# A change to a kernel

A Trainium2 kernel in raw Bass. Each change is traced through the code before it is run; then its result is given, and at the end why.

## The inputs

From the reference program:

~~~python
kernel_name = 'mk_adj_ffn_d1_adj_r2_904bc1'
~~~

The reference program's inputs, by name, type and shape:

~~~text
x: float32 [128, 128, 128]
adj: bool [128, 128, 128]
L0_gnn_W: float32 [128, 128]
L0_gnn_att_src: float32 [1, 4, 1, 32]
L0_gnn_att_dst: float32 [1, 4, 1, 32]
L0_ffn_ln1_w: float32 [128]
L0_ffn_ln2_w: float32 [128]
L0_ffn_wq: float32 [128, 128]
L0_ffn_wk: float32 [64, 128]
L0_ffn_wv: float32 [64, 128]
L0_ffn_wo: float32 [128, 128]
L0_ffn_router_w: float32 [8, 128]
L0_ffn_w1: float32 [8, 341, 128]
L0_ffn_w2: float32 [8, 128, 341]
L0_ffn_w3: float32 [8, 341, 128]
~~~

## The kernel

This version passes the check below. Parts that the changes do not touch are left out, as marked.

~~~python
from contextlib import ExitStack
import numpy as np
import concourse.bass as bass
from concourse import mybir
from concourse.alu_op_type import AluOpType as ALU
F32 = mybir.dt.float32
BF16 = mybir.dt.bfloat16
U8 = mybir.dt.uint8
U32 = mybir.dt.uint32
I32 = mybir.dt.int32
ACT = mybir.ActivationFunctionType
# ... lines 12 to 22 stand in the diff
NT = 2 * B + NE
TOK = B * L
# ... lines 25 to 27 left out
NW = NT // RING
NSMALL = 3 * NE + 1 + 2 * GB
# ... lines 30 to 49 stand in the diff
    small[:, 0:NE] = np.arange(NE)
    small[:, NE:2 * NE] = region
    small[:, 2 * NE] = p
    token = p[:, None] + np.arange(GB)[None] * L
    small[:, 3 * NE + 1:NSMALL] = np.tile(token - GB * L, (1, 2))
    small[:, NSMALL:NSMALL + GB * NE] = (token[:, :, None] + region).reshape(128, -1)
    small[:, NSMALL + GB * NE:] = np.tile(region - L, GB)
    e = np.arange(NE, dtype=np.float32)
    queue = np.zeros((128, 9 + NE * NE + NT16 * NE), np.float32)
# ... lines 59 to 68 stand in the diff
        def sb(name, shape, dt=F32):
            return ctx.enter_context(nc.sbuf_tensor(name, shape, dt))
        def sem(name):
            return ctx.enter_context(nc.semaphore(name))
        def two(name, shape, dt=F32):
            return [sb(f"{name}{i}", shape, dt) for i in range(2)]
# ... lines 75 to 78 left out
        ident = sb("ident", [128, 128])
        identb = sb("identb", [128, 128], BF16)
        tmp_f = sb("tmp_f", [128, 2, 128])
# ... lines 82 to 88 stand in the diff
        expno, region0, partno = small[:, 0:NE], small[:, NE:2 * NE], small[:, 2 * NE:2 * NE + 1]
        queue = sb("queue", [128, 9 + NE * NE + NT16 * NE])
        upto = queue[:, 9:9 + NE * NE].rearrange("p (a b) -> p a b", a=NE)
        tileno = queue[:, 9 + NE * NE:].rearrange("p (j e) -> p j e", e=NE)
        ln1c = sb("ln1c", [C, 1])
        ln2c = sb("ln2c", [C, 1])
        half = sb("half", [128, 2, GB])
        w_oc = sb("w_oc", [C, C])
# ... lines 97 to 104 stand in the diff
        w3_s = sb("w3_s", [C, NE, HID])
        w2_s = sb("w2_s", [128, NE, 3, C])
        xs = two("xs", [L, GB, C])
        adj8 = two("adj8", [L, GB, L], U8)
        mask = sb("mask", [L, GB, L], BF16)
# ... lines 110 to 131 stand in the diff
        fT, bs = sb("fT", [C, GB, L]), two("bs", [L, GB, C])
        lg, mx8, ix8 = sb("lg", [L, GB, NE]), sb("mx8", [L, GB, 8]), sb("ix8", [L, GB, 8], U32)
# ... lines 134 to 155 left out
        xT, sg, hu, hsT = two("xT", [C, 128]), two("sg", [128, HID]), two("hu", [128, HID]), two("hsT", [128, 3, 128])
        hg, ln2h = two("hg", [128, HID]), sb("ln2h", [C, 1])
        bank = [ctx.enter_context(nc.psum_tensor(f"bank{i}", [128, 512], F32)) for i in range(8)]
# ... lines 159 to 167 stand in the diff
        zs turn_dve turn_pool turn_pe turn_sp""".split()
        names += [f"{n}{r}" for n in ("xq",) for r in range(RING)]
# ... lines 170 to 178 stand in the diff
            def body(g, p, on):
                shifted = {"M": steps(g + 1, 1 - p), "B": steps(g - 1, 1 - p)}
                now = steps(g, p)
                for step in ORDER:
# ... lines 183 to 199 left out
            body(NG, 0, "ATE")
# ... lines 201 to 207 stand in the diff
        def nth_last(w, r):
# ... lines 209 to 212 left out
        def _(sp):
# ... lines 214 to 221 stand in the diff
            sp.dma_start(rout[:, 0:NE], router).then_inc(S["ld_c"], 16)
            for h in range(NH):
                sp.dma_start(att[h * HD:(h + 1) * HD, h:h + 1], att_src[h]).then_inc(S["ld_c"], 16)
                sp.dma_start(att[h * HD:(h + 1) * HD, NH + h:NH + h + 1], att_dst[h]).then_inc(S["ld_c"], 16)
            assert len(loads) + 1 + 2 * NH == NCONST
            def steps(g, p):
# ... lines 228 to 234 stand in the diff
                    if isinstance(n, int) and n == 1:
                        sp.dma_start(w1_s[:], w1).then_inc(S["ld_w"], 16)
                        sp.dma_start(w3_s[:], w3).then_inc(S["ld_w"], 16)
                        for c, (o, m) in enumerate(HC):
                            sp.dma_start(w2_s[0:m, :, c, :], w2[:, o:o + m, :].rearrange("e p c -> p e c")).then_inc(S["ld_w"], 16)
# ... lines 240 to 243 left out
                def load_tile(r):
# ... lines 245 to 256 left out
                    if is_last(w):
                        n = nth_last(w, r)
                        row = sp.value_load(rowi[0:1, n:n + 1], min_val=0, max_val=(NE * REGION - 1) * L)
                        src = routed[bass.ds(row, L), :]
                    else:
                        tile = sp.value_load(tri[p][0:1, r:r + 1], min_val=0, max_val=NE * REGION - 1)
                        src = by_tile[bass.ds(tile, 1)].rearrange("a p c -> p (a c)")
# ... lines 264 to 266 left out
                return {"nx": nx, "f": f, "l": load_tile}
            phase1(sp, steps)
            sp.wait_ge(S["bst0"], 16 * (NG // 2))
            sp.wait_ge(S["bst1"], 16 * (NG // 2))
            sp.wait_ge(S["zs"], 16 * NT)
        @block.gpsimd
        def _(pool):
# ... lines 274 to 288 stand in the diff
                    n, q = g + 1, 1 - p
                    pool.wait_ge(S[f"al{q}"], (n - q) * 8 + 16)
                    if late(n, 1):
                        pool.wait_ge(S["P_ps"], 4 * n)
                    pool.sem_inc(S["turn_pool"], 1)
                    pool.tensor_scalar(mask[:], adj8[q][:], BIG, -BIG, ALU.mult, ALU.add).then_inc(S["mask"], 1)
# ... lines 295 to 297 left out
                    pool.tensor_tensor(rstd[:], ve_g[:], half[:, 0, :], ALU.pow).then_inc(S["rstd"], 1)
                def na():
# ... lines 300 to 302 left out
                    pool.tensor_tensor(rr[:], va[:], half[:], ALU.pow).then_inc(S["norm_a"], 1)
                def ms_():
# ... lines 305 to 308 left out
                    pool.tensor_tensor(r3[:], ve_t[:], half[:, 0, :], ALU.pow).then_inc(S["r3"], 1)
                    if late(t, 2):
# ... lines 311 to 322 stand in the diff
                        pool.wait_ge(S["fx1"], t + 1)
                        pool.sem_inc(S["turn_pool"], 1)
                    pool.indirect_dma_start(routed, bass.IndirectOffsetOnAxis(slot[p][:, i:i + 1], 0),
                                            fx[i // GB][p][:, i % GB, :], None).then_inc(S[f"sc{p}"], 16)
# ... lines 327 to 332 left out
                def scatter(r):
# ... lines 334 to 342 left out
                    if late(k, 1):
# ... lines 344 to 360 stand in the diff
                        act.wait_ge(S["P_ps"], 4 * g)
                    act.activation(xnT[:].rearrange("c b l -> c (b l)"), g2[:], ACT.Copy).then_inc(S["xnT"], 1)
# ... lines 363 to 369 stand in the diff
                    if late(g, 1):
# ... lines 371 to 392 stand in the diff
                        act.wait_ge(S["ve_t"], t)
                        act.wait_ge(S["sq"], t)
                    for j in range(GB):
                        last = act.activation(sq[:, j, :], x2[:, j, :], ACT.Square, accum_out=ms[:, j:j + 1])
                    last.then_inc(S["sq"], 1)
                def f_():
# ... lines 399 to 404 left out
                    for j in range(GB):
                        last = act.activation(fx[1][p][:, j, 0:C], x2[:, j, :], ACT.Copy, scale=r3[:, j:j + 1])
                    last.then_inc(S["fx1"], 1)
                def lg_():
                    act.wait_ge(S["route"], ROUTE * t + 10)
                    act.activation(e8[:], d8[:], ACT.Exp).then_inc(S["e8"], 1)
                def exp1(j):
# ... lines 412 to 426 stand in the diff
                    if late(g, 1) or j >= 2:
                        act.wait_ge(S["pv1"], 4 * g + j - 1)
                    act.activation(pT1[j % 2][:].rearrange("c b l -> c (b l)"), g2[:], ACT.Copy).then_inc(S["pT1"], 1)
                def out2(j):
                    act.wait_ge(S["pT2_ps"], 4 * a + j + 1)
# ... lines 432 to 437 stand in the diff
                        act.activation(w1_s[:], w1_s[:], ACT.Copy, scale=ln2c[:]).then_inc(S["wscale"], 1)
                        act.activation(w3_s[:], w3_s[:], ACT.Copy, scale=ln2h[:]).then_inc(S["wscale"], 1)
                k8 = (g - 4) * RING
                def gate(r):
# ... lines 442 to 444 left out
                    act.activation(sg[r % 2][:], h1_p[:, 0:HID], ACT.Tanh, scale=0.5).then_inc(S["sg"], 1)
                def out_h(r):
                    act.wait_ge(S["htr"], k8 + r + 1)
                    if late(k8, 1) or r >= 2:
# ... lines 449 to 457 stand in the diff
        def _(dve):
            dve.wait_ge(S["ld_c"], 16 * NCONST)
# ... lines 460 to 466 left out
            dve.tensor_scalar(ln2h[:], ln2c[:], 0.5, None, ALU.mult)
            dve.memset(dend[:], 0.0)
# ... lines 469 to 481 stand in the diff
                def link(ins, last=True):
                    n_route[0] += 1
                    ins.then_inc(S["route"], 1)
                    if last:
                        dve.wait_ge(S["route"], ROUTE * t + n_route[0])
                def nx():
# ... lines 488 to 494 left out
                    for j in range(GB):
                        dve.wait_ge(S["st_g"], 4 * n + j + 1)
                        dve.sem_inc(S["turn_dve"], 1)
                        dve.bn_aggr(mv_g[:, j, :], st_g[:, j, :]).then_inc(S["mv_g"], 1)
# ... lines 499 to 505 stand in the diff
                    for j in range(GB):
                        dve.bn_stats(st_a[:, j, :], x1[pa][:, j, :]).then_inc(S["st_a"], 1)
                    for j in range(GB):
                        dve.wait_ge(S["st_a"], 4 * a + j + 1)
# ... lines 510 to 514 left out
                    dve.tensor_scalar(va[:, 1, :], v, 1.0 + EPS_RMS, EPS_RMS * EPS_LN, ALU.mult, ALU.add).then_inc(S["va"], 1)
                def xn_():
# ... lines 517 to 522 left out
                def hN_():
# ... lines 524 to 533 left out
                def wo_():
# ... lines 535 to 540 left out
                def ms_():
# ... lines 542 to 545 left out
                def f_():
                    dve.wait_ge(S["r3"], t + 1)
                    if late(t, 2):
                        dve.wait_ge(S[f"sc{p}"], 64 * (t - p))
# ... lines 550 to 588 stand in the diff
                        dve.wait_ge(S["e1"], 4 * g + j - 1)
                    u = ub[j % 2]
                    dve.scalar_tensor_tensor(out=u[:].rearrange("p h l -> p (h l)"), in0=tb[:].rearrange("p h l -> p (h l)"), scalar=0.2,
                                             in1=tb[:].rearrange("p h l -> p (h l)"), op0=ALU.mult, op1=ALU.max).then_inc(S["u"], 1)
# ... lines 593 to 595 left out
                    dve.tensor_reduce(nm1[:, j, :], u[:], AX.X, ALU.max, negate=True).then_inc(S["m1"], 1)
                def max2(j):
                    dve.wait_ge(S["s_ps"], 4 * a + j + 1)
                    if late(a, 1) and j == 0:
# ... lines 600 to 619 stand in the diff
                    dve.sem_inc(S["turn_dve"], 1)
                    for j in range(GB):
                        link(dve.max(mx8[:, j, :], lg[:, j, :]), j == GB - 1)
# ... lines 623 to 645 left out
                def route2():
# ... lines 647 to 688 left out
                def tab():
# ... lines 690 to 715 left out
                def out_x(r):
# ... lines 717 to 720 left out
                def gate(r):
# ... lines 722 to 726 left out
                def gated(r):
# ... lines 728 to 732 left out
                def weigh(r):
# ... lines 734 to 736 left out
                    if is_last(g - 4):
                        n = nth_last(g - 4, r)
# ... lines 739 to 753 stand in the diff
                return last
# ... lines 755 to 768 stand in the diff
                    if late(a, 1):
                        pe.wait_ge(S["y"], 4 * a)
                    flip(a1, hN).then_inc(S["hT_ps"], 1)
                def wo_():
                    pe.wait_ge(S["yT"], t + 1)
                    for j in range(GB):
                        last = pe.matmul(t2[:, j * C:(j + 1) * C], yT[:, j, :], wo_s[:], start=True, stop=True)
                    last.then_inc(S["wo_ps"], 1)
                def h_():
# ... lines 778 to 780 left out
                    w = NH * (HD + 1)
                    for j in range(GB):
# ... lines 783 to 806 stand in the diff
                        pe.wait_ge(S["hE"], 2 * g + 1)
                    else:
                        pe.wait_ge(S["t"], 4 * g + j)
                    ps = g0
                    pe.matmul(ps[:].rearrange("p (h l) -> p h l", h=NH), identb[:],
                              mask[:, j, :].unsqueeze(1).broadcast_to([L, NH, L]), start=True, stop=False)
                    for h in range(NH):
                        last = pe.matmul(ps[:, h * L:(h + 1) * L], wd[:, h, :], xnT[:, j, :], start=False, stop=h == NH - 1)
                    last.then_inc(S["P_ps"], 1)
                def score2(j):
                    if j == 0:
# ... lines 818 to 824 stand in the diff
                              causal[:].unsqueeze(1).broadcast_to([L, NH, L]), start=True, stop=False)
                    pe.matmul(a0[:], qT[:, j, :], kbd[:, j].rearrange("c h l -> c (h l)"), start=False, stop=True).then_inc(S["s_ps"], 1)
# ... lines 827 to 833 stand in the diff
                def probs2(j):
# ... lines 835 to 854 stand in the diff
                    flip(t2, fx[0][p]).then_inc(S["fT_ps"], 1)
                def lg_():
                    pe.wait_ge(S["fT"], t + 1)
                    for j in range(GB):
                        last = pe.matmul(t2[:, j * 128:(j + 1) * 128], fT[:, j, :], rout[:], start=True, stop=True)
                    last.then_inc(S["lg_ps"], 1)
                def rank():
                    pe.wait_ge(S["route"], ROUTE * t + 13)
                    for j in range(GB + 1):
                        o = t2[:, j * NE:(j + 1) * NE]
                        if j < GB:
                            last = pe.matmul(o, before[:], ohb[:, j, :], start=True, stop=j == 0)
                        for i in range(j):
                            last = pe.matmul(o, onesb[:], ohb[:, i, :], start=j == GB and i == 0, stop=i == j - 1)
# ... lines 869 to 895 left out
                def turn_h(r):
# ... lines 897 to 899 left out
                    for c, (o, n) in enumerate(HC):
                        last = pe.transpose(hs_p[0:n, c * 128:(c + 1) * 128], hu[r % 2][:, o:o + n], ident[:])
                    last.then_inc(S["htr"], 1)
                def down(r):
                    e = expert(r)
                    pe.wait_ge(S["hsT"], k8 + r + 1)
                    for c, (o, n) in enumerate(HC):
# ... lines 907 to 913 stand in the diff
def kernel(**inputs):
    import concourse.bacc as bacc
# ... lines 916 to 933 stand in the diff
    }
    arrays = {"in_" + k: np.ascontiguousarray(v) for k, v in arrays.items()}
    nc = bacc.Bacc("TRN2", target_bir_lowering=False, num_devices=1)
    args = [nc.dram_tensor(k, v.shape, mybir.dt.from_np(v.dtype), kind="ExternalInput").ap() for k, v in arrays.items()]
# ... lines 938 to 941 left out
~~~

## The check

Each version is built for the chip and then run in the instruction-level simulator with its race detector on. The run must end, and the outputs must be finite and agree with the reference within bounds. A version can fail by a data race, a semaphore race, a deadlock, NaN or inf, wrong values, a read of memory that it has not written, or a refusal by the build. The simulator fills memory that was never written with NaN and refuses most reads of bytes that still belong to an earlier tile.

## Change 1, to the kernel above

~~~diff
--- before.py
+++ after.py
@@ -12,11 +12,13 @@
 AX = mybir.AxisListType
 B, L, C = 128, 128, 128
 NH, HD = 4, 32
+NKV = NH // 2
+QK = (NH + NKV) * HD
+QKV = QK + NKV * HD
 NE, HID = 8, 341
 GB = 4
 NG = B // GB
-GW, HW = HD + 2, HD + 1
-SKEW = HD - 1
+GW = HD + 1
 HC = [(0, 128), (128, 128), (256, HID - 256)]
 ROW = C + 2
 REGION = B + 1
@@ -30,20 +32,19 @@
 SKIP = float(2 ** 20)
 EPS_LN, EPS_RMS, EPS_TOP = 1e-5, 1e-6, 1e-9
 ROUTE = 28
-ORDER = """T.yT G.xn A.hN E.l.0 E.l.1 E.x.0 G.h E.u.0 E.g.0 E.l.2 G.p1.0 E.t.0 E.x.1 A.q E.u.1 T.wo E.g.1 G.p1.1 E.x.2 T.ms E.s.0 A.kr E.d.0 A.k E.u.2 G.o1.0
-E.t.1 A.v E.s.1 T.f E.s.2 A.kk E.l.3 E.g.2 E.d.1 T.sc.0 G.p1.2 G.v1.0 E.x.3 A.s2.0 E.t.2 T.lg G.o1.1 E.u.3 T.sc.1 A.o2.0 E.d.2 G.v1.1 A.s2.1 E.x.4
-E.g.3 T.sc.2 A.v2.0 T.rank E.l.4 T.sc.3 G.o1.2 E.u.4 E.t.3 A.s2.2 E.s.3 A.o2.1 E.x.5 E.g.4 E.d.3 E.l.5 E.l.6 N.nx E.u.5 T.sc.4 E.t.4 G.p1.3 E.x.6
-A.s2.3 A.v2.1 G.v1.2 E.g.5 E.d.4 T.sc.5 E.u.6 E.s.4 E.t.5 T.sc.6 A.o2.2 T.tab E.d.5 E.g.6 E.x.7 G.o1.3 A.v2.2 G.v1.3 E.t.6 E.u.7 E.g.7 T.sc.7 E.d.6
-M.na E.s.5 A.o2.3 E.t.7 A.v2.3 E.d.7 E.s.6 E.l.7 E.s.7""".split()
+ORDER = """T.yT G.xn A.hN E.l.0 E.l.1 E.x.0 G.h E.u.0 E.g.0 E.l.2 G.p1.0 E.t.0 E.x.1 A.q E.u.1 T.wo E.g.1 G.p1.1 E.x.2 T.ms E.s.0 E.d.0 A.v A.k E.u.2 G.o1.0
+E.t.1 E.s.1 T.f E.s.2 A.kk E.l.3 E.g.2 E.d.1 T.sc.0 G.p1.2 G.v1.0 E.x.3 A.s2.0 E.t.2 T.lg G.o1.1 E.u.3 T.sc.1 A.o2.0 E.d.2 G.v1.1 A.s2.1 E.x.4 E.g.3
+T.sc.2 A.v2.0 T.rank E.l.4 T.sc.3 G.o1.2 E.u.4 E.t.3 A.s2.2 E.s.3 A.o2.1 E.x.5 E.g.4 E.d.3 E.l.5 E.l.6 N.nx E.u.5 T.sc.4 E.t.4 G.p1.3 E.x.6 A.s2.3
+A.v2.1 G.v1.2 E.g.5 E.d.4 T.sc.5 E.u.6 E.s.4 E.t.5 T.sc.6 A.o2.2 T.tab E.d.5 E.g.6 E.x.7 G.o1.3 A.v2.2 G.v1.3 G.ot E.t.6 E.u.7 E.g.7 T.sc.7 E.d.6 M.na
+E.s.5 A.o2.3 E.t.7 A.v2.3 A.rb E.d.7 E.s.6 E.l.7 E.s.7""".split()
 def tables():
     inv = (1.0 / 10000.0 ** (np.arange(0, HD, 2, dtype=np.float32) / HD)).astype(np.float32)
     fr = np.outer(np.arange(L, dtype=np.float32), inv)
     emb = np.concatenate([fr, fr], -1)
-    cos, sin = np.cos(emb).T.astype(np.float32), np.sin(emb).T.astype(np.float32)
-    sin = np.concatenate([-sin[:HD // 2], sin[HD // 2:]])
-    cos, sin = np.tile(cos, (NH, 1)), np.tile(sin, (NH, 1))
+    cos, sin = np.cos(emb).astype(np.float32), np.sin(emb).astype(np.float32)
+    sin = np.concatenate([-sin[:, :HD // 2], sin[:, HD // 2:]], 1)
     scale = np.float32(1.0) / np.sqrt(np.float32(HD))
-    rope = np.stack([cos * scale, sin * scale, cos, sin], 1).astype(np.float32)
+    rope = np.stack([np.concatenate([v * scale] * NH + [v] * NKV, 1) for v in (cos, sin)], 1).astype(np.float32)
     p = np.arange(128, dtype=np.float32)
     small = np.zeros((128, NSMALL + 2 * GB * NE), np.float32)
     region = np.arange(NE) * REGION * L + L
@@ -59,10 +60,10 @@
     queue[:, 0:9] = np.arange(9) * REGION + 1
     queue[:, 9:9 + NE * NE] = (e[None] <= e[:, None]).reshape(-1)
     queue[:, 9 + NE * NE:] = np.repeat(np.arange(NT16), NE)
-    return {"rope": rope.reshape(128, 4 * L), "queue": queue, "ident": np.eye(128, dtype=np.float32),
+    return {"rope": rope.reshape(128, 2 * QK), "queue": queue, "ident": np.eye(128, dtype=np.float32),
             "causal": np.where(np.tril(np.ones((L, L), bool)), 0.0, -BIG).astype(np.float32),
             "before": (p[:, None] < p[None]).astype(np.float32), "small": small}
-def gnn_moe_block(nc, x, adj, W, WT, att_src, att_dst, ln1, ln2, wq, wqr, wk, wkr, wv, wo, router,
+def gnn_moe_block(nc, x, adj, W, WT, att_src, att_dst, ln1, ln2, wqkv, wo, router,
                   w1, w3, w2, rope_h, ident_h, causal_h, before_h, small_h, queue_h, out):
     ctx = ExitStack()
     with ctx:
@@ -82,7 +83,7 @@
         causal = sb("causal", [128, 128], BF16)
         before = sb("before", [128, 128], BF16)
         onesb = sb("onesb", [128, 128], BF16)
-        rope = sb("rope", [128, 4, L])
+        rope = sb("rope", [128, 2, QK])
         small = sb("small", [128, NSMALL + 2 * GB * NE])
         tok_reg = small[:, NSMALL:NSMALL + GB * NE].rearrange("p (b e) -> p b e", e=NE)
         fore = small[:, NSMALL + GB * NE:].rearrange("p (b e) -> p b e", e=NE)
@@ -97,8 +98,7 @@
         att = sb("att", [C, 2 * NH])
         wh = sb("wh", [C, NH, HD + 1])
         wd = sb("wd", [C, NH, L])
-        projw = sb("projw", [C, 4, C])
-        wv_s = sb("wv_s", [C, C])
+        projw = sb("projw", [C, QKV])
         wo_s = sb("wo_s", [C, C])
         rout = sb("rout", [C, 128])
         w1_s = sb("w1_s", [C, NE, HID])
@@ -110,22 +110,24 @@
         st_g, mv_g = sb("st_g", [L, GB, 6]), sb("mv_g", [L, GB, 2])
         ve_g, rstd = sb("ve_g", [L, GB]), sb("rstd", [L, GB])
         xn, xnT = sb("xn", [L, GB, C]), sb("xnT", [C, GB, L])
-        hE = sb("hE", [L, GB, NH * GW + 1])
+        hE = sb("hE", [L, GB, NH, GW])
         tb, ub = sb("tb", [L, NH, L]), two("ub", [L, NH, L])
         nm1 = sb("nm1", [L, GB, NH])
         p1, pT1 = two("p1", [L, NH, L]), two("pT1", [L, NH, L])
-        ri1, og = sb("ri1", [L, GB, NH]), sb("og", [L, GB, C])
+        sum1, ri1 = sb("sum1", [L, GB, NH]), sb("ri1", [L, GB, NH])
+        ogT, og = sb("ogT", [C, GB, L]), sb("og", [L, GB, C])
         x1 = two("x1", [L, GB, C])
         st_a, mv_a = sb("st_a", [L, GB, 6]), sb("mv_a", [L, GB, 2])
         va, rr = sb("va", [L, 2, GB]), sb("rr", [L, 2, GB])
         z, hN, hT = two("z", [L, GB, C]), sb("hN", [L, GB, C]), sb("hT", [C, GB, L])
-        qa, qb, qT = sb("qa", [C, GB, L]), sb("qb", [C, GB, L]), sb("qT", [C, GB, L])
-        ka, kb, kk = sb("ka", [C, GB, L]), sb("kb", [C, GB, L]), sb("kk", [C, GB, L])
+        qc, qs, qk = sb("qc", [L, GB, QK]), sb("qs", [L, GB, QK]), sb("qk", [L, GB, QK])
+        qT = sb("qT", [C, GB, L])
         kbd = sb("kbd", [C, GB, NH, L])
-        vE = sb("vE", [L, GB, NH * HW + 2])
+        vE = sb("vE", [L, GB, NKV * HD])
         nm2 = sb("nm2", [L, GB, NH])
         p2, pT2 = two("p2", [L, NH, L]), two("pT2", [L, NH, L])
-        ri2, y = sb("ri2", [L, GB, NH]), two("y", [L, GB, C])
+        sum2, ri2 = sb("sum2", [L, GB, NH]), sb("ri2_", [L, GB, NH])
+        riE, yU = two("riE", [L, GB, C]), two("yU", [C, GB, L])
         yT, x2, sq = sb("yT", [C, GB, L]), sb("x2", [L, GB, C]), sb("sq", [L, GB, C])
         ms, ve_t, r3 = sb("ms", [L, GB]), sb("ve_t", [L, GB]), sb("r3", [L, GB])
         fx = [two(f"fx{k}", [L, GB, ROW]) for k in range(2)]
@@ -159,9 +161,10 @@
         g0, g2, a0, a1, t2, m0, m1, m2 = bank
         gp = [g0, g2]
         x_p, h1_p, h3_p, hs_p, y_p = m0, m0, m1, m2, m2
+        by_two = [ps[:].rearrange("p (b n) -> p b n", b=2) for ps in (a0, a1)]
         names = """ld_c ld_w prep0 prep prep_ps half_ ready wscale xl0 xl1 al0 al1
-        mask st_g mv_g ve_g rstd xn xnT_ps xnT hp_ps hE P_ps t u m1 e1 pT1_ps pT1 pv1 ri1 og x1
-        st_a mv_a va norm_a z hN hT_ps hT proj qa qb qT ka kb kk kd kp vE s_ps m2 e2
+        mask st_g mv_g ve_g rstd xn xnT_ps xnT hp_ps hE P_ps t u m1 e1 pT1_ps pT1 pv1 ogT og_ps ri1 riE og x1
+        st_a mv_a va norm_a z hN hT_ps hT proj qc qs qk qT_ps kT_ps qT kd kp vE s_ps m2 e2
         pT2_ps pT2 pv2 ri2 y yT_ps yT wo_ps x2 sq ve_t r3 fx fx1 fT_ps fT lg_ps route e8 onehot
         rank_ps base bst0 bst1 sc0 sc1 pad padsc tabw table
         last xtr xT h1 h3 htr sg hg hu hsT yp ys
@@ -170,9 +173,6 @@
         TABLE = 14
         S = {n: sem("s_" + n) for n in names}
         block = ctx.enter_context(nc.Block())
-        def heads(ps, at, n):
-            a = ps[:, 0:1]
-            return bass.AP(a.tensor, a.offset + at, [a.ap[0], [128 + SKEW, NH], [1, n]])
         def late(v, k):
             return not isinstance(v, int) or v >= k
         def phase1(eng, steps):
@@ -201,7 +201,7 @@
             body(NG + 1, 1, "TE")
             for w in range(NW - 3, NW):
                 body(w + 4, w % 2, "E")
-        NCONST = 17 + 2 * NH
+        NCONST = 13 + 2 * NH
         by_tile = routed.rearrange("(n p) c -> n p c", p=L)
         def is_last(w):
             return isinstance(w, int) and w >= NW - 2
@@ -214,8 +214,7 @@
             loads = [(ident[:], ident_h), (tmp_f[:, 0, :], causal_h), (tmp_f[:, 1, :], before_h),
                      (small[:], small_h), (queue[:], queue_h), (rope[:].rearrange("p a b -> p (a b)"), rope_h),
                      (ln1c[:], ln1.rearrange("(c a) -> c a", a=1)), (ln2c[:], ln2.rearrange("(c a) -> c a", a=1)),
-                     (w_oc[:], W), (wv_s[:], wv), (wo_s[:], wo), (wh[:, :, 0:HD], WT.rearrange("c (h d) -> c h d", h=NH))]
-            loads += [(projw[:, i, :], s) for i, s in enumerate((wq, wqr, wk, wkr))]
+                     (w_oc[:], W), (projw[:], wqkv), (wo_s[:], wo), (wh[:, :, 0:HD], WT.rearrange("c (h d) -> c h d", h=NH))]
             for d, s in loads:
                 sp.dma_start(d, s).then_inc(S["ld_c"], 16)
             sp.wait_ge(S["prep0"], 2)
@@ -228,7 +227,7 @@
                 def nx():
                     n, q = g + 1, 1 - p
                     if late(n, 2):
-                        sp.wait_ge(S["x1"], 4 * (n - 1))
+                        sp.wait_ge(S["x1"], n - 1)
                         sp.wait_ge(S["mask"], n - 1)
                     sp.dma_start(xs[q][:], x[bass.ds(n * GB, GB)].rearrange("b l c -> l b c")).then_inc(S[f"xl{q}"], 16)
                     sp.dma_start(adj8[q][:], adj[bass.ds(n * GB, GB)].rearrange("b l c -> l b c")).then_inc(S[f"al{q}"], 16)
@@ -274,15 +273,13 @@
             pool.memset(att[:], 0.0).then_inc(S["prep0"], 1)
             pool.memset(rout[:], 0.0).then_inc(S["prep0"], 1)
             pool.memset(half[:], -0.5).then_inc(S["half_"], 1)
-            pool.memset(hE[:], 1.0).then_inc(S["ready"], 0 + 1)
             pool.memset(padx[:], 0.0).then_inc(S["prep0"], 1)
             pool.wait_ge(S["prep0"], 3)
             pool.iota(padx[:, :, C].bitcast(I32), pattern=[[L, GB]], base=0,
                       channel_multiplier=1).then_inc(S["ready"], 1)
-            pool.memset(vE[:], 1.0).then_inc(S["ready"], 1)
             pool.memset(kbd[:], 0.0).then_inc(S["ready"], 1)
             pool.wait_ge(S["half_"], 1)
-            pool.wait_ge(S["ready"], 4)
+            pool.wait_ge(S["ready"], 2)
             def steps(g, p):
                 a, t = g - 1, g - 2
                 def nx():
@@ -311,12 +308,12 @@
                         pool.wait_ge(S[f"bst{p}"], 8 * (t - p))
                     pool.wait_ge(S["x2"], t + 1)
                     pool.tensor_tensor(bs[p][:], x1[p][:], x2[:], ALU.add).then_inc(S["base"], 1)
-                def v1(j):
-                    pool.wait_ge(S["og"], 4 * g + j + 1)
-                    if j == 0 and late(g, 2):
+                def ot():
+                    pool.wait_ge(S["og"], g + 1)
+                    if late(g, 2):
                         pool.wait_ge(S["hN"], 4 * (g - 1))
                         pool.wait_ge(S["base"], g - 1)
-                    pool.tensor_tensor(x1[p][:, j, :], xs[p][:, j, :], og[:, j, :], ALU.add).then_inc(S["x1"], 1)
+                    pool.tensor_tensor(x1[p][:], xs[p][:], og[:], ALU.add).then_inc(S["x1"], 1)
                 def sc(i):
                     if i == 0:
                         pool.wait_ge(S["route"], ROUTE * t + ROUTE)
@@ -344,17 +341,12 @@
                         pool.wait_ge(S["zs"], 16 * k)
                     pool.indirect_dma_start(out_rows, bass.IndirectOffsetOnAxis(xt[r][:, C:C + 1].bitcast(I32), 0),
                                             ys[r][:], None, compute_op=ALU.add).then_inc(S["zs"], 16)
-                return {"nx": nx, "na": na, "ms": ms_, "v1": v1, "sc": sc, "s": scatter}
+                return {"nx": nx, "na": na, "ms": ms_, "ot": ot, "sc": sc, "s": scatter}
             phase1(pool, steps)
         @block.scalar
         def _(act):
             def steps(g, p):
-                a, t = g - 1, g - 2
-                def yT_():
-                    act.wait_ge(S["yT_ps"], t + 1)
-                    if late(t, 1):
-                        act.wait_ge(S["wo_ps"], t)
-                    act.activation(yT[:].rearrange("c b l -> c (b l)"), t2[:], ACT.Copy).then_inc(S["yT"], 1)
+                a, t, pa = g - 1, g - 2, 1 - p
                 def xn_():
                     act.wait_ge(S["xnT_ps"], g + 1)
                     if late(g, 1):
@@ -363,7 +355,7 @@
                 def hN_():
                     act.wait_ge(S["hT_ps"], a + 1)
                     if late(a, 1):
-                        act.wait_ge(S["proj"], 5 * a)
+                        act.wait_ge(S["proj"], 2 * a)
                     act.activation(hT[:].rearrange("c b l -> c (b l)"), a1[:], ACT.Copy).then_inc(S["hT"], 1)
                 def h():
                     act.wait_ge(S["hp_ps"], g + 1)
@@ -371,22 +363,25 @@
                         act.wait_ge(S["pv1"], 4 * g)
                         act.wait_ge(S["t"], 4 * g)
                     for i in range(2):
-                        act.activation(hE[:, 2 * i:2 * i + 2, 0:NH * GW].rearrange("p b (h w) -> p b h w", w=GW)[:, :, :, 0:HD + 1],
-                                       gp[i][:, 0:2 * NH * (HD + 1)].rearrange("p (b h w) -> p b h w", b=2, h=NH),
-                                       ACT.Copy).then_inc(S["hE"], 1)
+                        act.activation(hE[:, 2 * i:2 * i + 2].rearrange("p b h w -> p (b h w)"),
+                                       gp[i][:, 0:2 * NH * GW], ACT.Copy).then_inc(S["hE"], 1)
                 def v():
-                    act.wait_ge(S["proj"], 5 * a + 5)
                     if late(a, 1):
                         act.wait_ge(S["pv2"], 4 * a)
-                    act.activation(vE[:, :, 0:NH * HW].rearrange("p b (h w) -> p b h w", w=HW)[:, :, :, 0:HD],
-                                   a0[:].rearrange("p (b h w) -> p b h w", b=GB, h=NH), ACT.Copy).then_inc(S["vE"], 1)
+                    for i in range(2):
+                        act.wait_ge(S["proj"], 2 * a + i + 1)
+                        act.wait_ge(S["qs"], 4 * a + 2 * i + 2)
+                        last = act.activation(vE[:, 2 * i:2 * i + 2, :], by_two[i][:, :, QK:QKV], ACT.Copy)
+                    last.then_inc(S["vE"], 1)
                 def kk_():
-                    act.wait_ge(S["kk"], a + 1)
+                    act.wait_ge(S["qT_ps"], a + 1)
                     if late(a, 1):
                         act.wait_ge(S["s_ps"], 4 * a)
+                    act.activation(qT[:].rearrange("c b l -> c (b l)"), a0[:], ACT.Copy).then_inc(S["qT"], 1)
+                    act.wait_ge(S["kT_ps"], a + 1)
                     for h in (2, 3):
                         o = slice(h * HD, (h + 1) * HD)
-                        act.activation(kbd[o, :, h, :], kk[o, :, :], ACT.Copy).then_inc(S["kp"], 1)
+                        act.activation(kbd[o, :, h, :], a1[o, :].rearrange("c (b l) -> c b l", b=GB), ACT.Copy).then_inc(S["kp"], 1)
                 def wo_():
                     act.wait_ge(S["x2"], t + 1)
                     if late(t, 1):
@@ -412,15 +407,21 @@
                     act.wait_ge(S["m1"], 4 * g + j + 1)
                     if late(g, 1) or j >= 2:
                         act.wait_ge(S["pT1_ps"], 4 * g + j - 1)
+                    if late(g, 1) and j == 0:
+                        act.wait_ge(S["ri1"], g)
                     for h in range(NH):
-                        last = act.activation(p1[j % 2][:, h, :], ub[j % 2][:, h, :], ACT.Exp, bias=nm1[:, j, h:h + 1])
+                        last = act.activation(p1[j % 2][:, h, :], ub[j % 2][:, h, :], ACT.Exp, bias=nm1[:, j, h:h + 1],
+                                              accum_out=sum1[:, j, h:h + 1])
                     last.then_inc(S["e1"], 1)
                 def exp2(j):
                     act.wait_ge(S["m2"], 4 * a + j + 1)
                     if late(a, 1) or j >= 2:
                         act.wait_ge(S["pT2_ps"], 4 * a + j - 1)
+                    if late(a, 1) and j == 0:
+                        act.wait_ge(S["ri2"], a)
                     for h in range(NH):
-                        last = act.activation(p2[j % 2][:, h, :], a0[:, h * L:(h + 1) * L], ACT.Exp, bias=nm2[:, j, h:h + 1])
+                        last = act.activation(p2[j % 2][:, h, :], a0[:, h * L:(h + 1) * L], ACT.Exp, bias=nm2[:, j, h:h + 1],
+                                              accum_out=sum2[:, j, h:h + 1])
                     last.then_inc(S["e2"], 1)
                 def out1(j):
                     act.wait_ge(S["pT1_ps"], 4 * g + j + 1)
@@ -432,6 +433,16 @@
                     if late(a, 1) or j >= 2:
                         act.wait_ge(S["pv2"], 4 * a + j - 1)
                     act.activation(pT2[j % 2][:].rearrange("c b l -> c (b l)"), a1[:], ACT.Copy).then_inc(S["pT2"], 1)
+                def values1(j):
+                    act.wait_ge(S["pv1"], 4 * g + j + 1)
+                    if late(g, 1):
+                        act.wait_ge(S["og_ps"], g)
+                    act.activation(ogT[:, j, :], g2[:, 0:L], ACT.Copy).then_inc(S["ogT"], 1)
+                def values2(j):
+                    act.wait_ge(S["pv2"], 4 * a + j + 1)
+                    if late(a, 2):
+                        act.wait_ge(S["yT"], a - 1)
+                    act.activation(yU[pa][:, j, :], a1[:, 0:L], ACT.Copy).then_inc(S["y"], 1)
                 def rank():
                     if isinstance(g, int) and g == 2:
                         act.wait_ge(S["ld_w"], 16 * 5)
@@ -449,9 +460,9 @@
                         act.wait_ge(S["yp"], k8 + r - 1)
                     act.activation(hsT[r % 2][:, 0:2, :].rearrange("p a b -> p (a b)"), hs_p[:, 0:256], ACT.Copy)
                     act.activation(hsT[r % 2][0:HC[2][1], 2, :], hs_p[0:HC[2][1], 256:384], ACT.Copy).then_inc(S["hsT"], 1)
-                return {"yT": yT_, "xn": xn_, "hN": hN_, "h": h, "v": v, "kk": kk_, "wo": wo_, "f": f_, "lg": lg_, "rank": rank,
+                return {"xn": xn_, "hN": hN_, "h": h, "v": v, "kk": kk_, "wo": wo_, "f": f_, "lg": lg_, "rank": rank, "v1": values1, "v2": values2,
                         "p1": exp1, "s2": exp2, "o1": out1, "o2": out2, "u": gate, "t": out_h}
-            act.wait_ge(S["ready"], 4)
+            act.wait_ge(S["ready"], 2)
             act.wait_ge(S["prep"], 1)
             phase1(act, steps)
         @block.vector
@@ -469,13 +480,12 @@
             dve.tensor_copy(taken[0][:], queue[:, 0:NE + 1])
             dve.tensor_copy(taken[1][:], queue[:, 0:NE + 1])
             dve.tensor_scalar(projw[:], projw[:], ln1c[:], None, ALU.mult)
-            dve.tensor_scalar(wv_s[:], wv_s[:], ln1c[:], None, ALU.mult)
             dve.tensor_scalar(rout[:], rout[:], ln2c[:], None, ALU.mult)
             dve.wait_ge(S["prep_ps"], 1)
             dve.tensor_copy(wh[:, :, HD], a0[:, 0:NH])
             dve.tensor_copy(wd[:], a0[:, NH:2 * NH].unsqueeze(2).broadcast_to([C, NH, L])).then_inc(S["prep"], 1)
             dve.wait_ge(S["prep"], 1)
-            dve.wait_ge(S["ready"], 4)
+            dve.wait_ge(S["ready"], 2)
             def steps(g, p):
                 a, t, pa = g - 1, g - 2, 1 - p
                 n_route = [0]
@@ -499,7 +509,7 @@
                     dve.wait_ge(S["mv_g"], 4 * n + 4)
                     dve.tensor_scalar(ve_g[:], mv_g[:, :, 1], EPS_LN, None, ALU.add).then_inc(S["ve_g"], 1)
                 def na():
-                    dve.wait_ge(S["x1"], 4 * a + 4)
+                    dve.wait_ge(S["x1"], a + 1)
                     if late(a, 1):
                         dve.wait_ge(S["norm_a"], a)
                         dve.wait_ge(S["hN"], 4 * a)
@@ -550,39 +560,37 @@
                     for j in range(GB):
                         dve.tensor_scalar(fx[0][p][:, j, 0:C], x2[:, j, :], r3[:, j:j + 1], None,
                                           ALU.mult).then_inc(S["fx"], 1)
-                def turn(dst, src, i, n):
-                    dve.wait_ge(S["proj"], 5 * a + n)
-                    return dve.tensor_tensor(dst[:], src[:].rearrange("c (b l) -> c b l", b=GB),
-                                             rope[:, i, :].unsqueeze(1).broadcast_to([C, GB, L]), ALU.mult)
+                def parted(v, half):
+                    return v.rearrange("p b (h a i) -> p b h a i", a=2, i=HD // 2)[:, :, :, half, :]
                 def q_():
                     if late(a, 1):
+                        dve.wait_ge(S["qk"], a)
+                        dve.wait_ge(S["kT_ps"], a)
+                    for i in range(2):
+                        two_b, src = slice(2 * i, 2 * i + 2), by_two[i][:, :, 0:QK]
+                        dve.wait_ge(S["proj"], 2 * a + i + 1)
+                        dve.tensor_tensor(qc[:, two_b, :], src, rope[:, 0:1, :].broadcast_to([L, 2, QK]), ALU.mult).then_inc(S["qc"], 1)
+                        for half_ in range(2):
+                            dve.tensor_tensor(parted(qs[:, two_b, :], half_), parted(src, 1 - half_),
+                                              parted(rope[:, 1:2, :], half_).broadcast_to([L, 2, NH + NKV, HD // 2]),
+                                              ALU.mult).then_inc(S["qs"], 1)
+                    dve.wait_ge(S["qc"], 2 * a + 2)
+                    dve.wait_ge(S["qs"], 4 * a + 4)
+                    dve.tensor_tensor(qk[:], qc[:], qs[:], ALU.add).then_inc(S["qk"], 1)
+                def kk_():
+                    dve.wait_ge(S["kT_ps"], a + 1)
+                    if late(a, 1):
                         dve.wait_ge(S["s_ps"], 4 * a)
-                        dve.wait_ge(S["kp"], 2 * a)
-                        dve.wait_ge(S["kd"], 2 * a)
-                    turn(qa, a0, 0, 1).then_inc(S["qa"], 1)
-                    turn(qb, a1, 1, 2).then_inc(S["qb"], 1)
-                    dve.wait_ge(S["qa"], a + 1)
-                    dve.wait_ge(S["qb"], a + 1)
-                    dve.tensor_tensor(qT[:], qa[:], qb[:], ALU.add).then_inc(S["qT"], 1)
-                def k_():
-                    turn(ka, a0, 2, 3).then_inc(S["ka"], 1)
-                def kr_():
-                    turn(kb, a1, 3, 4).then_inc(S["kb"], 1)
-                def kk_():
-                    dve.wait_ge(S["ka"], a + 1)
-                    dve.wait_ge(S["kb"], a + 1)
-                    dve.tensor_tensor(kk[:], ka[:], kb[:], ALU.add).then_inc(S["kk"], 1)
-                    dve.wait_ge(S["kk"], a + 1)
                     for h in (0, 1):
                         o = slice(h * HD, (h + 1) * HD)
-                        dve.tensor_copy(kbd[o, :, h, :], kk[o, :, :]).then_inc(S["kd"], 1)
+                        dve.tensor_copy(kbd[o, :, h, :], a1[o, :].rearrange("c (b l) -> c b l", b=GB)).then_inc(S["kd"], 1)
                 def scores1(j):
                     dve.wait_ge(S["P_ps"], 4 * g + j + 1)
                     dve.wait_ge(S["hE"], 2 * g + 2)
                     if late(g, 1) or j:
                         dve.wait_ge(S["u"], 4 * g + j)
                     dve.tensor_tensor(tb[:], g0[:].rearrange("p (h l) -> p h l", h=NH),
-                                      hE[:, j, 0:NH * GW].rearrange("p (h w) -> p h w", w=GW)[:, :, HD:HD + 1].broadcast_to([L, NH, L]),
+                                      hE[:, j, :, HD:HD + 1].broadcast_to([L, NH, L]),
                                       ALU.add).then_inc(S["t"], 1)
                     dve.wait_ge(S["t"], 4 * g + j + 1)
                     if late(g, 1) or j >= 2:
@@ -600,20 +608,32 @@
                         dve.wait_ge(S["e2"], 4 * a)
                     dve.tensor_reduce(nm2[:, j, :], a0[:].rearrange("p (h l) -> p h l", h=NH), AX.X, ALU.max,
                                       negate=True).then_inc(S["m2"], 1)
-                def mix(j, ps, pv, ri, s_ri, dst, s_dst, one, n):
-                    dve.wait_ge(S[pv], 4 * n + j + 1)
-                    dve.reciprocal(ri[:, j, :], heads(ps, one, 1).rearrange("p h a -> p (h a)")).then_inc(S[s_ri], 1)
-                    dve.wait_ge(S[s_ri], 4 * n + j + 1)
-                    dve.tensor_tensor(dst[:, j, :].rearrange("p (h d) -> p h d", h=NH), heads(ps, 0, HD),
-                                      ri[:, j, :].unsqueeze(2).broadcast_to([L, NH, HD]), ALU.mult).then_inc(S[s_dst], 1)
-                def mix1(j):
-                    if late(g, 1) and j == 0:
-                        dve.wait_ge(S["x1"], 4 * g)
-                    mix(j, g2, "pv1", ri1, "ri1", og, "og", GW - 1, g)
-                def mix2(j):
-                    if late(a, 2) and j == 0:
+                def ot():
+                    dve.wait_ge(S["e1"], 4 * g + 4)
+                    if late(g, 1):
+                        dve.wait_ge(S["x1"], g)
+                    dve.reciprocal(ri1[:], sum1[:]).then_inc(S["ri1"], 1)
+                    dve.wait_ge(S["ri1"], g + 1)
+                    dve.wait_ge(S["og_ps"], g + 1)
+                    dve.tensor_tensor(og[:].rearrange("p b (h d) -> p (b h) d", h=NH),
+                                      g2[:].rearrange("p (n d) -> p n d", d=HD),
+                                      ri1[:].rearrange("p b h -> p (b h)").unsqueeze(2).broadcast_to([L, GB * NH, HD]),
+                                      ALU.mult).then_inc(S["og"], 1)
+                def rb():
+                    dve.wait_ge(S["e2"], 4 * a + 4)
+                    if late(a, 2):
                         dve.wait_ge(S["yT_ps"], a - 1)
-                    mix(j, a1, "pv2", ri2, "ri2", y[pa], "y", HD, a)
+                    dve.reciprocal(ri2[:], sum2[:]).then_inc(S["ri2"], 1)
+                    dve.wait_ge(S["ri2"], a + 1)
+                    dve.tensor_copy(riE[pa][:].rearrange("p b (h d) -> p (b h) d", h=NH),
+                                    ri2[:].rearrange("p b h -> p (b h)").unsqueeze(2).broadcast_to([L, GB * NH, HD])).then_inc(S["riE"], 1)
+                def yT_():
+                    dve.wait_ge(S["yT_ps"], t + 1)
+                    dve.wait_ge(S["y"], 4 * t + 4)
+                    if late(t, 1):
+                        dve.wait_ge(S["wo_ps"], t)
+                    dve.tensor_tensor(yT[:].rearrange("c b l -> c (b l)"), t2[:], yU[p][:].rearrange("c b l -> c (b l)"),
+                                      ALU.mult).then_inc(S["yT"], 1)
                 def route1():
                     dve.wait_ge(S["lg_ps"], t + 1)
                     link(dve.tensor_copy(lg[:], t2[:].rearrange("p (b n) -> p b n", b=GB)[:, :, 0:NE]))
@@ -739,15 +759,15 @@
                         dve.tensor_scalar(ys[r][:], y_p[:, 0:C], xt[r][:, C + 1:C + 2], fresh[:, n:n + 1], ALU.mult, ALU.mult).then_inc(S["ys"], 1)
                     else:
                         dve.tensor_scalar(ys[r][:], y_p[:, 0:C], xt[r][:, C + 1:C + 2], None, ALU.mult).then_inc(S["ys"], 1)
-                return {"nx": nx, "na": na, "xn": xn_, "hN": hN_, "wo": wo_, "ms": ms_, "f": f_, "q": q_, "k": k_, "kr": kr_, "kk": kk_, "lg": route1,
-                        "rank": route2, "tab": tab, "p1": scores1, "s2": max2, "v1": mix1, "v2": mix2, "x": out_x, "u": gate, "g": gated, "d": weigh}
+                return {"nx": nx, "na": na, "xn": xn_, "hN": hN_, "wo": wo_, "ms": ms_, "f": f_, "q": q_, "kk": kk_, "lg": route1,
+                        "rank": route2, "tab": tab, "p1": scores1, "s2": max2, "ot": ot, "rb": rb, "yT": yT_, "x": out_x, "u": gate, "g": gated, "d": weigh}
             phase1(dve, steps)
         @block.tensor
         def _(pe):
             pe.wait_ge(S["ld_c"], 16 * NCONST)
             pe.matmul(a0[:, 0:2 * NH], w_oc[:], att[:], start=True, stop=True).then_inc(S["prep_ps"], 1)
             pe.wait_ge(S["prep"], 1)
-            pe.wait_ge(S["ready"], 4)
+            pe.wait_ge(S["ready"], 2)
             def flip(ps, src, n=GB):
                 for j in range(n):
                     last = pe.transpose(ps[:, j * 128:(j + 1) * 128], src[:, j, 0:128], ident[:])
@@ -755,14 +775,17 @@
             def steps(g, p):
                 a, t, pa = g - 1, g - 2, 1 - p
                 def yT_():
-                    pe.wait_ge(S["y"], 4 * t + 4)
+                    pe.wait_ge(S["riE"], t + 1)
                     if late(t, 1):
                         pe.wait_ge(S["route"], ROUTE * t)
-                    flip(t2, y[p]).then_inc(S["yT_ps"], 1)
+                    flip(t2, riE[p]).then_inc(S["yT_ps"], 1)
+                def ot():
+                    pe.wait_ge(S["ogT"], 4 * g + 4)
+                    flip(g2, ogT).then_inc(S["og_ps"], 1)
                 def xn_():
                     pe.wait_ge(S["xn"], 4 * g + 4)
                     if late(g, 1):
-                        pe.wait_ge(S["og"], 4 * g)
+                        pe.wait_ge(S["og"], g)
                     flip(g2, xn).then_inc(S["xnT_ps"], 1)
                 def hN_():
                     pe.wait_ge(S["hN"], 4 * a + 4)
@@ -783,24 +806,23 @@
                         last = pe.matmul(gp[j // 2][:, (j % 2) * w:(j % 2 + 1) * w], xnT[:, j, :],
                                          wh[:].rearrange("c h w -> c (h w)"), start=True, stop=True)
                     last.then_inc(S["hp_ps"], 1)
-                hTf = hT[:].rearrange("c b l -> c (b l)")
                 def q_():
                     pe.wait_ge(S["hT"], a + 1)
                     if late(a, 1):
                         pe.wait_ge(S["e2"], 4 * a)
-                    pe.matmul(a0[:], projw[:, 0, :], hTf, start=True, stop=True).then_inc(S["proj"], 1)
-                    pe.matmul(a1[:], projw[:, 1, :], hTf, start=True, stop=True).then_inc(S["proj"], 1)
+                    for j in range(GB):
+                        last = pe.matmul(by_two[j // 2][:, j % 2, :], hT[:, j, :], projw[:], start=True, stop=True)
+                        if j % 2:
+                            last.then_inc(S["proj"], 1)
                 def k_():
-                    pe.wait_ge(S["qa"], a + 1)
-                    pe.matmul(a0[:], projw[:, 2, :], hTf, start=True, stop=True).then_inc(S["proj"], 1)
-                def kr_():
-                    pe.wait_ge(S["qb"], a + 1)
-                    pe.matmul(a1[:], projw[:, 3, :], hTf, start=True, stop=True).then_inc(S["proj"], 1)
-                def v_():
-                    pe.wait_ge(S["ka"], a + 1)
-                    for j in range(GB):
-                        last = pe.matmul(a0[:, j * C:(j + 1) * C], hT[:, j, :], wv_s[:], start=True, stop=True)
-                    last.then_inc(S["proj"], 1)
+                    pe.wait_ge(S["qk"], a + 1)
+                    pe.wait_ge(S["vE"], a + 1)
+                    flip(a0, qk).then_inc(S["qT_ps"], 1)
+                    for j in range(GB):
+                        to, k2 = slice(j * L, (j + 1) * L), qk[:, j, NH * HD:QK]
+                        pe.transpose(a1[0:NKV * HD, to], k2, ident[:])
+                        last = pe.matmul(a1[NKV * HD:C, to], k2, ident[:], start=True, stop=True)
+                    last.then_inc(S["kT_ps"], 1)
                 def term1(j):
                     pe.wait_ge(S["mask"], g + 1)
                     if j == 0:
@@ -818,7 +840,6 @@
                         pe.wait_ge(S["qT"], a + 1)
                         pe.wait_ge(S["kd"], 2 * a + 2)
                         pe.wait_ge(S["kp"], 2 * a + 2)
-                        pe.wait_ge(S["vE"], a + 1)
                     else:
                         pe.wait_ge(S["e2"], 4 * a + j)
                     pe.matmul(a0[:].rearrange("p (h l) -> p h l", h=NH), identb[:],
@@ -827,7 +848,7 @@
                 def probs1(j):
                     pe.wait_ge(S["e1"], 4 * g + j + 1)
                     if j:
-                        pe.wait_ge(S["og"], 4 * g + j)
+                        pe.wait_ge(S["ogT"], 4 * g + j)
                     else:
                         pe.wait_ge(S["hE"], 2 * g + 2)
                     flip(g2, p1[j % 2]).then_inc(S["pT1_ps"], 1)
@@ -835,20 +856,16 @@
                     pe.wait_ge(S["e2"], 4 * a + j + 1)
                     if j:
                         pe.wait_ge(S["y"], 4 * a + j)
-                    else:
-                        pe.wait_ge(S["kb"], a + 1)
                     flip(a1, p2[j % 2]).then_inc(S["pT2_ps"], 1)
                 def values1(j):
                     pe.wait_ge(S["pT1"], 4 * g + j + 1)
                     for h in range(NH):
-                        o = h * (GW - SKEW)
-                        last = pe.matmul(g2[:, h * 128:(h + 1) * 128], pT1[j % 2][:, h, :], hE[:, j, o:o + 128], start=True, stop=True)
+                        last = pe.matmul(g2[h * HD:(h + 1) * HD, 0:L], hE[:, j, h, 0:HD], pT1[j % 2][:, h, :], start=True, stop=True)
                     last.then_inc(S["pv1"], 1)
                 def values2(j):
                     pe.wait_ge(S["pT2"], 4 * a + j + 1)
                     for h in range(NH):
-                        o = h * (HW - SKEW)
-                        last = pe.matmul(a1[:, h * 128:(h + 1) * 128], pT2[j % 2][:, h, :], vE[:, j, o:o + 128], start=True, stop=True)
+                        last = pe.matmul(a1[h * HD:(h + 1) * HD, 0:L], vE[:, j, h % NKV * HD:(h % NKV + 1) * HD], pT2[j % 2][:, h, :], start=True, stop=True)
                     last.then_inc(S["pv2"], 1)
                 def f_():
                     pe.wait_ge(S["fx"], 4 * t + 4)
@@ -907,7 +924,7 @@
                         last = pe.matmul(y_p[:, 0:C], hsT[r % 2][0:n, c, :], w2_s[0:n, bass.ds(e, 1), c, :].rearrange("p a c -> p (a c)"),
                                          start=c == 0, stop=c == 2)
                     last.then_inc(S["yp"], 1)
-                return {"yT": yT_, "xn": xn_, "hN": hN_, "wo": wo_, "h": h_, "t": turn_h, "q": q_, "k": k_, "kr": kr_, "v": v_, "f": f_, "lg": lg_,
+                return {"yT": yT_, "ot": ot, "xn": xn_, "hN": hN_, "wo": wo_, "h": h_, "t": turn_h, "q": q_, "k": k_, "f": f_, "lg": lg_,
                         "rank": rank, "p1": term1, "s2": score2, "o1": probs1, "o2": probs2, "v1": values1, "v2": values2,
                         "x": turn_x, "u": up, "d": down}
             phase1(pe, steps)
@@ -916,18 +933,14 @@
     from concourse.bass_utils import run_bass_kernel_spmd
     a = {k.replace("L0_", ""): np.asarray(v) for k, v in inputs.items()}
     tb = tables()
-    wqh = a["ffn_wq"].reshape(NH, HD, C)
-    wkh = np.repeat(a["ffn_wk"].reshape(NH // 2, HD, C), 2, 0)
-    wvh = np.repeat(a["ffn_wv"].reshape(NH // 2, HD, C), 2, 0)
-    def turned(w):
-        return np.concatenate([w[:, HD // 2:], w[:, :HD // 2]], 1)
-    def cols(w):
-        return w.reshape(C, C).T
+    def grouped(w):
+        return w.reshape(NKV, 2, HD, C).swapaxes(0, 1).reshape(C, C)
+    wqkv = np.concatenate([grouped(a["ffn_wq"]), a["ffn_wk"], a["ffn_wv"]])
     arrays = {
         "x": a["x"], "adj": a["adj"], "W": a["gnn_W"], "WT": a["gnn_W"].T,
         "att_src": a["gnn_att_src"].reshape(NH, HD, 1), "att_dst": a["gnn_att_dst"].reshape(NH, HD, 1),
-        "ln1": a["ffn_ln1_w"], "ln2": a["ffn_ln2_w"], "wq": cols(wqh), "wqr": cols(turned(wqh)),
-        "wk": cols(wkh), "wkr": cols(turned(wkh)), "wv": cols(wvh), "wo": a["ffn_wo"].T, "router": a["ffn_router_w"].T,
+        "ln1": a["ffn_ln1_w"], "ln2": a["ffn_ln2_w"], "wqkv": wqkv.T,
+        "wo": grouped(a["ffn_wo"].T), "router": a["ffn_router_w"].T,
         "w1": a["ffn_w1"].transpose(2, 0, 1), "w3": a["ffn_w3"].transpose(2, 0, 1), "w2": a["ffn_w2"].transpose(0, 2, 1),
         "rope_h": tb["rope"], "ident_h": tb["ident"], "causal_h": tb["causal"], "before_h": tb["before"],
         "small_h": tb["small"], "queue_h": tb["queue"],
~~~

### Trace

**Step 1. The hunks in order.**
- Constants: NKV=2, QK=192, QKV=256, GW=33; HW and SKEW go.
- ORDER: A.kr goes; A.v precedes A.k; G.ot and A.rb appear.
- tables: token-major rope [128, 2, 192]. The signature takes `wqkv`.
- SBUF: rope, projw, hE, vE change; ogT, sum1, qc, qs, qk, sum2, riE, yU come; qa, qb, ka, kb, kk, y, wv_s go.
- Banks: `by_two` views a0 and a1. Semaphores: ogT, og_ps, riE, qc, qs, qk, qT_ps, kT_ps come.
- NCONST 13+2*NH; SP loads; `x1` counted once per group.
- Pool: hE and vE memsets go, `ready` is 2; `ot` replaces `v1`.
- ACT: yT leaves; v, kk, h, exp1, exp2 change; values1/2 come.
- DVE: q, kk, ot, rb, yT; k, kr and mix go.
- PE: yT, ot, q, k, values; host weights are grouped.

**Step 2. Constants and start-up.** `loads` holds 6 tables, 2 norms and 4 weights, which is 12. 12+1+8=21, and NCONST=13+8=21, so the assert holds. `ready` gets one increment from iota and one from the kbd memset; every printed wait asks for 2. Does anything still need the ones in hE or vE? Column HD of hE is written by the h copy: each bank supplies 2*4*33=264 columns, matching `w = NH * (HD + 1)` twice. The matmuls now read only 0:HD, and vE is wholly written by `v`. No unwritten byte is left behind by the removed memsets.

**Step 3. Projection.** PE writes `by_two[j // 2][:, j % 2, :]`, 256 fp32 each, so j=0,1 fill a0 and j=2,3 fill a1, exactly 2 KiB per bank. Each is a one-matmul group, so clearing bits for the second does not hurt the first. `proj` rises 2 per group; for a=0 the DVE waits are 1 and 2; for a=5 they are 11 and 12. ACT hN waits `2 * a`, all earlier reads of hT. Earlier a0 reads end through e2>=4a, and a1 reads through y>=4a in PE hN and hT>=a+1.

**Step 4. ACT and DVE on one bank.** Can ACT's v read a0 while DVE reads it? The PSUM page of the Trainium skill says that two engines reading one bank and quadrant collide. DVE on bank i issues qc and then two qs. ACT waits `qs >= 4 * a + 2 * i + 2`: 2 then 4 for a=0. At 2, DVE has moved to a1; at 4 it has finished a1. The wait keeps the reads apart.

**Step 5. Rope.** `parted` gives [128, 2, 6, 16]: three free dimensions, source b step 256, h step 32, i step 1; the table broadcasts b. One PSUM and one SBUF input is legal. Half 0 of qs takes source half 1 times -sin, half 1 takes source half 0 times sin, as rotation requires. The table is four scaled copies and two plain ones, 192 wide. The sum waits qc>=2a+2 and qs>=4a+4. Reuse of qc and qs waits qk>=a; reuse of qk waits kT_ps>=a, after the last matmul that reads it.

**Step 6. Transposes of q and k.** PE k waits qk and vE, so both banks' readers are finished. q goes to a0 as [C, L] per j. k2 is [128, 64]; the transpose fills partitions 0-63 of a1, and the identity matmul fills 64-127, an M of 64 starting at 64. Different quadrants, so bits do not mix. ACT reads a0, then a1 at partitions 64 and 96; DVE reads a1 at 0 and 32. Do they collide in a1? The quadrants differ, which the Trainium skill's PSUM page measured as clean. PE's next a0 write waits qT, kd and kp. Its next a1 write, o2.0, follows those by e2. kbd reuse waits s_ps>=4a on both engines.

**Step 7. Head order.** `grouped` puts original head 2*kv+r at r*2+kv. Rows of k repeat kv0, kv1, kv0, kv1, and v uses h % 2. wo's rows are permuted by the same function. All three agree.

**Step 8. GNN values.** `g2[h*HD:(h+1)*HD, 0:L]` gets a [32,128] product of hE and pT1: out[d,l] sums over s. Output starts are 0, 32, 64, 96, the starts the TensorE page of the Trainium skill lists. All use the full row range, so no row-tile conflict. j=0: o1 flips into g2, ACT copies, v1 writes, ACT copies to ogT, and o1.1 waits ogT>=4g+1. j=3 ends with ogT=4g+4, which PE ot awaits. DVE ot waits og_ps, and the next xn waits og>=g. ogT reuse waits og_ps>=g. Transposed back, the layout is [L, (h d)], 16 runs of 32, matching ri1's 16 values.

**Step 9. Sums.** exp1 writes each sum column once; the reciprocal waits e1>=4g+4, and the next group's exp1(0) waits ri1>=g. exp2 does the same with e2 and ri2. Could ri2 be overwritten while the previous copy reads it? The next body's DVE yT waits yT_ps, which PE issued after riE, so that copy had completed.

**Step 10. riE, yU, yT.** Group a uses parity pa; later t uses p, the same slot. riE reuse waits yT_ps>=a-1 and yU reuse waits yT>=a-1: for a=2 both demand group 0 done. DVE yT waits yT_ps and y>=4t+4, and wo_ps>=t for the output. PE wo waits yT before rewriting t2. Numerator and reciprocal both stand as [C, b, L].

**Step 11. x1 and SP.** SP nx waits x1>=n-1: n=2 needs group 0, whose xs slot it refills. Pool ot waits hN>=4(g-1) and base>=g-1 before x1[p]. DVE waits x1>=g before ri1 and og are rewritten. na waits a+1. Counts agree.

**Step 12. Order and deadlock.** v1.0, o1.1, v1.1, o1.2, v1.2, o1.3, v1.3, ot, M.na come in that order. v2.0 precedes o2.1, v2.1 precedes o2.2, v2.2 precedes o2.3, and rb follows s2.3. o2.0 precedes s2.2 and o2.1 precedes s2.3. ri1, ri2 and riE waits at the body's head refer to the previous body. None of these waits points forward in ORDER. The waits in left-out lines cannot be followed.

**Step 13. Space.** In floats per partition: rope -128, projections -384, hE -20, ogT +512, sums +32, q/k -256, vE -280, riE/yU +1024. Net +500, 2000 bytes; the total cannot be formed.

**Step 14. Forecast.** No printed line gives a fault. The riskiest new access is the shared reading of a0 and a1 by ACT and DVE, closed by `act.wait_ge(S["qs"], 4 * a + 2 * i + 2)`. What remains is builder acceptance of outputs at partition 96 and unseen waits. A pass is expected.

Verdict before the run: it passes the check (chance of passing: 84 in 100).

### Result

The version passed the check.

## Why change 1 passed

A near version failed with a data race:

~~~text
PsumBankConflict: PSUM bank conflict (core 0): Activation READ(bank3) and the earlier DVE READ(bank3) both use PSUM bank 3, partitions 0-31, and nothing orders them: the earlier instruction is DVE instruction #86 and engine Activation is only synchronized with DVE instructions through #85.
Prior Instruction I-13717 : DVE TensorCopy wait:S[s_kT_ps]>=1 out=[dt.float32@kbd_set:[[2048, 32], [512, 4], [1, 128]]] in=[dt.float32@bank3_set:[[512, 32], [1, 512]]]  update:S[s_kd]++1
[cut]
~~~

From that version to this one:

~~~diff
--- before.py
+++ after.py
@@ -367,8 +367,9 @@
                                        gp[i][:, 0:2 * NH * GW], ACT.Copy).then_inc(S["hE"], 1)
                 def v():
-                    act.wait_ge(S["proj"], 2 * a + 2)
                     if late(a, 1):
                         act.wait_ge(S["pv2"], 4 * a)
                     for i in range(2):
+                        act.wait_ge(S["proj"], 2 * a + i + 1)
+                        act.wait_ge(S["qs"], 4 * a + 2 * i + 2)
                         last = act.activation(vE[:, 2 * i:2 * i + 2, :], by_two[i][:, :, QK:QKV], ACT.Copy)
                     last.then_inc(S["vE"], 1)
@@ -380,6 +381,6 @@
                     act.wait_ge(S["kT_ps"], a + 1)
                     for h in (2, 3):
-                        o, kv = slice(h * HD, (h + 1) * HD), slice(h % NKV * HD, (h % NKV + 1) * HD)
-                        act.activation(kbd[o, :, h, :], a1[kv, :].rearrange("c (b l) -> c b l", b=GB), ACT.Copy).then_inc(S["kp"], 1)
+                        o = slice(h * HD, (h + 1) * HD)
+                        act.activation(kbd[o, :, h, :], a1[o, :].rearrange("c (b l) -> c b l", b=GB), ACT.Copy).then_inc(S["kp"], 1)
                 def wo_():
                     act.wait_ge(S["x2"], t + 1)
@@ -819,5 +820,7 @@
                     flip(a0, qk).then_inc(S["qT_ps"], 1)
                     for j in range(GB):
-                        last = pe.transpose(a1[0:NKV * HD, j * L:(j + 1) * L], qk[:, j, NH * HD:QK], ident[:])
+                        to, k2 = slice(j * L, (j + 1) * L), qk[:, j, NH * HD:QK]
+                        pe.transpose(a1[0:NKV * HD, to], k2, ident[:])
+                        last = pe.matmul(a1[NKV * HD:C, to], k2, ident[:], start=True, stop=True)
                     last.then_inc(S["kT_ps"], 1)
                 def term1(j):
~~~

The version could most easily have broken where DVE and ACT both read `a1`, which is bank 3, to fill `kbd`. After `kT_ps` nothing orders the two engines there. DVE reads partitions 0-31 and 32-63 (h=0,1); ACT reads `a1[o, :]` at 64-95 and 96-127 (h=2,3). Those bytes exist because `pe.matmul(a1[NKV * HD:C, to], k2, ident[:], start=True, stop=True)` writes a second copy of the 64 k rows, while the transpose fills 0-63. `kT_ps` rises only after the last of these.

In the near version k was only in partitions 0-63, and ACT read `a1[kv, :]`: 0-31 for h=2 and 32-63 for h=3. The message shows a DVE TensorCopy into `kbd_set` from `bank3_set`, with 32 partitions and a wait on `s_kT_ps`, against an ACT read of partitions 0-31. ACT is synchronized with DVE only through #85, and the copy is #86. The ACT instruction's own line is cut; it is likely the h=2 copy.

The deciding rule is in the message and in the Trainium skill's PSUM page: two engines may not use one bank and quadrant together, reads included, while different quadrants were measured clean. Neither version was run on a chip.

The trace in hindsight. The forecast was right. Step 6 decided it: it asked whether ACT and DVE collide in `a1`, placed ACT at 64 and 96 and DVE at 0 and 32, and traced the upper copy to the identity matmul. That is the place where the near version failed. Step 14 ranked the shared reading during `q` and `v` as the riskiest; the near message names a `kbd` copy instead, although the near version also lacked the `qs` wait in `v`. The recounts hold: NCONST is 21, and the space change is +500 floats, 2000 bytes. The pass settles the doubts about the builder accepting an output at partition 96, about space, and about a deadlock through waits in left-out lines, on which steps 12 and 14 rested.

To carry over. When a change makes two engines read one PSUM tile after the same semaphore, list the partitions of each read per bank and 32-partition quadrant. If unordered reads share a quadrant they conflict, and if they are moved apart, check that the new quadrant is written before that semaphore rises.
